# A change to a kernel

A Trainium2 kernel in Tile. Each change is traced through the code before it is run; then its result is given, and at the end why.

## The inputs

From the reference program:

~~~python
kernel_name = 'mk_gnn_resnorm_d2_gnn_r16_c739b2'
~~~

The reference program's inputs, by name, type and shape:

~~~text
x: float32 [6250, 256]
src: int32 [100000]
dst: int32 [100000]
edge_attr_64: float32 [100000, 64]
L0_gnn_W1: float32 [320, 256]
L0_gnn_b1: float32 [256]
L0_gnn_W2: float32 [256, 256]
L0_gnn_b2: float32 [256]
L0_gnn_Wg: float32 [320, 256]
L0_gnn_bg: float32 [256]
L0_gnn_gamma: float32 [256]
L0_gnn_beta: float32 [256]
L1_gnn_W: float32 [256, 256]
L1_gnn_b: float32 [256]
~~~

## The kernel

This version passes the check below. Parts that the changes do not touch are left out, as marked.

~~~python
import math
from contextlib import ExitStack
import numpy as np
import concourse.bass as bass
import concourse.tile as tile
from concourse import mybir
from concourse.bass import ds
from concourse._compat import with_exitstack
F32 = mybir.dt.float32
F32R = mybir.dt.float32r
F16 = mybir.dt.float16
I32 = mybir.dt.int32
U8 = mybir.dt.uint8
AF = mybir.ActivationFunctionType
OP = mybir.AluOpType
AX = mybir.AxisListType
N, E, H, DE = 6250, 100000, 256, 64
NB = 49
NP = NB * 128
NT = 782
EP = NT * 128
NPAIR = NT // 2
NK = (NB + 1) // 2
# ... lines 24 to 29 stand in the diff
CC = (0, 7, 4)
CN = [-(-NB // c) if c else 0 for c in CC]
SETS = ((0, 1), (1, 16), (16, 18))
# ... lines 33 to 39 stand in the diff
            u = (k + 0.5) / E
            v = min(max(u + s * z * math.sqrt(u * (1 - u) / E), 0.0), 1.0)
            if s < 0 and k < z * z:
                v = 0.0
# ... lines 44 to 63 stand in the diff
    t1 = max(t for t in range(NT) if B0[t] < b1) + 1
# ... lines 65 to 113 stand in the diff
class Plan:
    def __init__(self):
        self.clock, self.ready, self.left = {}, {}, 0
    def add(self, eng, us, fn, *after, rank=0, since=0.0):
        t = {"eng": eng, "us": us, "fn": fn, "rank": (rank, self.left), "at": since, "next": [], "wait": 0, "end": None}
        self.left += 1
        for a in after:
            a, lat = a if isinstance(a, tuple) else (a, LAT[eng])
            if a is None:
                continue
            if a["end"] is not None:
                t["at"] = max(t["at"], a["end"] + lat)
            else:
                a["next"].append((t, lat))
                t["wait"] += 1
        if not t["wait"]:
            self.ready.setdefault(eng, []).append(t)
        return t
# ... lines 132 to 155 left out
def gnn_kernel(ctx, tc, x, xT, src, dst, eaT, wx, we, b1g, W2, b2, gamma, beta, WT, bL, win, out):
    nc = tc.nc
    V, SC, PE, PO = nc.vector, nc.scalar, nc.tensor, nc.gpsimd
# ... lines 159 to 165 left out
    def ctile(name, shape, dt=F32):
        return consts.tile(shape, dt, name=name)
    ident = ctile("ident", [128, 128])
    with tc.tile_pool(name="jp", bufs=1) as jpp:
        jp = jpp.tile([128, 128], I32, name="jp")
        PO.iota(jp, pattern=[[1, 128]], base=0, channel_multiplier=-1)
        V.tensor_scalar(ident, jp, 0.0, None, op0=OP.is_equal)
    id16 = ctile("id16", [128, 128], F16)
    V.tensor_copy(id16, ident)
    iot = ctile("iot", [128, 1024], F16)
# ... lines 176 to 197 stand in the diff
    def split(dst_hi, dst_lo, s):
        SC.activation(dst_hi, s, AF.Copy)
# ... lines 200 to 206 left out
        hi = pool.tile(list(raw.shape), F32R, name=name + "h")
        lo = pool.tile(list(raw.shape), F32R, name=name + "l")
# ... lines 209 to 223 left out
    eap = l0.enter_context(tc.tile_pool(name="eap", bufs=2))
# ... lines 225 to 240 left out
        lo = eap.tile([128, CH // 2], F32R, name="eal", bufs=1)
# ... lines 242 to 248 left out
    with tc.tile_pool(name="pwc", bufs=1) as pwc, tc.tile_pool(name="pw", bufs=3) as pw, \
            tc.tile_pool(name="pp", bufs=7, space=bass.MemoryType.PSUM) as pp:
# ... lines 251 to 257 left out
        def prep_split(g):
            n = SIZES[g] * 128
            xh = pw.tile([128, 2, 768], F32R, name="xh")
# ... lines 261 to 269 stand in the diff
        for g in range(3):
# ... lines 271 to 283 stand in the diff
            for c in range(0, n, 512):
                pz = pp.tile([128, 512], F32, name="ps")
                m = min(512, n - c)
                PE.matmul(pz[:, :m], one, row_[:, c:c + m], start=True, stop=True)
                SC.activation(to[:, c:c + m], pz[:, :m], AF.Copy)
        wz = pwc.tile([128, 512], F16, name="wz")
        V.memset(wz, 0.0)
# ... lines 291 to 339 stand in the diff
            lambda: V.scalar_tensor_tensor(c2[:, 1:NS], sh[:, :NS - 1], 1.0, c2[:, 1:NS], op0=OP.add, op1=OP.mult),
# ... lines 341 to 356 stand in the diff
        V.memset(rc, -1.0)
        for g in range(len(SIZES)):
# ... lines 359 to 376 left out
                ps = pp.tile([128, 512], F32, name="ps")
# ... lines 378 to 390 left out
        pz = pp.tile([128, 512], F32, name="ps")
        PE.matmul(pz[:, :1], ones32, badf[:, 0:1], start=True, stop=True)
# ... lines 393 to 411 stand in the diff
        ops = [lambda: V.tensor_scalar(y.bitcast(I32), v.bitcast(I32), -0.5, float(0x5f3759df),
                                       op0=OP.mult, op1=OP.add)]
        for _ in range(3):
# ... lines 415 to 420 left out
        bs = slice(2 * k, 2 * k + n)
# ... lines 422 to 427 left out
        S = [None]
# ... lines 429 to 475 left out
    def hop1_out(plan, b, A, fin, name, *after):
        g = []
        def hi():
            g.append(fin.tile([128, 2, 256], F16, name=name))
            SC.activation(g[0][:, 0, :], A(), AF.Copy, scale=dinv2[:, b:b + 1])
        def lo():
            V.scalar_tensor_tensor(g[0][:, 1, :], A(), dinv2[:, b:b + 1], g[0][:, 0, :], op0=OP.mult, op1=OP.subtract)
            nc.sync.dma_start(T2d[b * 128:(b + 1) * 128, :], g[0].rearrange("p h f -> p (h f)"))
        return plan.add("DVE", 0.4, lo, plan.add("ACT", 0.36, hi, *after))
    def out_loads(pool, fin):
        bLb = row(pool, "bLb", bL)
        hi, lo = (pool.tile([128, 2, 256], F32R, name="wt" + n_) for n_ in "hl")
# ... lines 488 to 492 left out
    def hop2_out(plan, b, A, fin, psp, lane, turn, consts_, pl_free, *after):
        WTh, WTl, bLb = consts_
        M = {}
# ... lines 496 to 533 left out
        for e, us, f in (
                ("DVE", 0.34, lambda: V.reduce_max(sm(0), M["l"], axis=AX.X)),
                ("DVE", 0.07, lambda: V.tensor_scalar(sm(1), sm(0), -1.0, None, op0=OP.mult)),
                ("ACT", 0.5, exps),
                ("ACT", 0.1, lambda: SC.activation(sm(3), sm(2), AF.Ln)),
                ("DVE", 0.07, lambda: V.tensor_add(sm(4), sm(3), sm(0))),
                ("DVE", 0.4, lambda: V.scalar_tensor_tensor(M["y"], M["l"], sm(4), M["x1b"], op0=OP.subtract,
                                                            op1=OP.add)),
                ("DVE", 0.34, lambda: V.bn_stats(M["bn"], M["y"])),
                ("DVE", 0.08, lambda: V.bn_aggr(M["mv"], M["bn"])),
                ("DVE", 0.07, lambda: V.tensor_scalar(sm(5), M["mv"][:, 1:2], EPS, None, op0=OP.add)),
                ("DVE", 0.07, root), *[("DVE", 0.07, lambda: next(M["ops"])())] * 9,
                ("DVE", 0.2, store)):
            t = plan.add(e, us, f, t)
        return read, pl, t
# ... lines 549 to 558 stand in the diff
        def carries(self, i):
            return self.q > 0 and i > 0
# ... lines 561 to 570 left out
                self.ob[t] = self.pools[0].tile([128, NR * self.gm], F16, name="ob", bufs=OB[self.q])
# ... lines 572 to 575 left out
        def build(self, i):
            t0, t1, g = self.G[i]
            self.pb[i] = p = self.pools[1]()
            for c in range(1 if NR * g <= 512 else 2):
# ... lines 580 to 583 left out
                if self.carries(i):
                    k = self.slot(t0)
                    PE.matmul(p[:, c, :(r1 - r0) * g].rearrange("p (r g) -> p r g", g=g)[:, :, 0],
                              self.oa[(t0 - 1) // 4][:, :, (t0 - 1) % 4], self.oc[k // 4][:, r0:r1, k % 4],
# ... lines 588 to 603 stand in the diff
                p = p[:, 0, :NR * g].rearrange("p (r g) -> p r g", g=g)
# ... lines 605 to 611 left out
        def plan(self, P, rank, zeros):
            for i in range(len(self.G)):
# ... lines 614 to 622 left out
                self.done[i] = P.add(e, us, lambda i=i: self.put(i), self.built[i], self.done.get(i - 1),
                                 *[z for c, z in zeros if self.col + first_node(self.q, t0)[1] + g >= c], rank=rank)
        def last_of(self, b):
# ... lines 626 to 632 stand in the diff
        wk = l0.enter_context(tc.tile_pool(name="wk", bufs=3))
        bw = l0.enter_context(tc.tile_pool(name="bw0", bufs=2))
        psp = l0.enter_context(tc.tile_pool(name="psp", bufs=1, space=bass.MemoryType.PSUM))
# ... lines 636 to 645 stand in the diff
        def gather(i):
            pg_t[i] = gat.tile([128, 2, 512], F32, name="pg")
            for j in range(2):
                t = 2 * i + j
                PO.indirect_dma_start(out=pg_t[i][:, j, :], out_offset=None, in_=Pt[:, :],
                                      in_offset=bass.IndirectOffsetOnAxis(ap=srcs[:, t:t + 1], axis=0))
# ... lines 652 to 679 left out
        def stC(i):
            for j in range(2):
                e = slice(j * 128, (j + 1) * 128)
                for a, w in ((hh_t[i], W2h), (hl_t[i], W2h), (hh_t[i], W2l)):
                    for k in range(2):
                        PE.matmul(psC[i % 2][:, j, :], a[:, k, e], w[:, k, :], start=False, stop=True,
                                  skip_group_check=True)
        def msg(i):
            m_t[i] = wk.tile([128, 2, 256], F32, name="m")
            V.tensor_mul(m_t[i], psC[i % 2], g_t[i])
        def msg_hi(i):
            mh_t[i] = wk.tile([128, 2, 256], F16, name="mh")
            SC.activation(mh_t[i], m_t[i], AF.Copy)
# ... lines 693 to 721 stand in the diff
            nc.sync.dma_start(xb_t[k][:, :n, :],
                              x[k * 256:k * 256 + n * 128, :].rearrange("(a p) f -> p a f", p=128))
            xbb_t[k] = fin.tile([128, 2, 256], F32, name="xbb")
            PO.tensor_add(xbb_t[k][:, :n], xb_t[k][:, :n], betb[:, :n])
# ... lines 726 to 762 stand in the diff
                if c[1] == odd:
                    c[1] = next(c[0], None)
                    if c[1] is None:
                        sums.remove(c)
        def fill(ns, upto=None):
            n, all_ = 0, ns > 1e6
            while chains and ns > 0:
                if upto is not None and not any(k <= upto for k, _ in chains):
                    break
                k, c = chains[n % min(2, len(chains))]
                f = c.pop(0)
                if f is None:
                    if not all_:
                        break
                    continue
                f()
                ns -= getattr(f, "ns", 200 if len(chains) < 2 else 130)
# ... lines 780 to 798 stand in the diff
                stA(i)
# ... lines 800 to 807 left out
            if c + 1 < NCHK:
                if o < 2:
                    ea_hi(c + 1, o)
                if o == 2:
# ... lines 812 to 821 stand in the diff
                onehot(i - 1)
            if i < len(low.G):
                low.hots(i)
            fill(900 if len(chains) < 2 else 1300)
            if i < NPAIR:
                relu_lo(i)
# ... lines 828 to 838 stand in the diff
        ap_ = hops.enter_context(tc.tile_pool(name="ap", bufs=1, reuse_waits="tile"))
        A = ap_.tile([128, NR, AW[0]], U8, name="A")
# ... lines 841 to 847 left out
    with hops:
        def hop(h, T):
            with ExitStack() as es:
# ... lines 851 to 910 stand in the diff
                        V.tensor_add(M["a"], psU, gt[:, b, 0, :])
# ... lines 912 to 929 stand in the diff
                    units = [(int(b >= b1), [b]) for b in range(bN)]
# ... lines 931 to 953 left out
                def dense(u, r):
# ... lines 955 to 958 left out
                    for q in range(2):
                        if h == 1:
                            PE.matmul(a, c, gt[:, r, q, :], start=(r == 0 and q == 0), stop=True,
                                      skip_group_check=True)
                        else:
                            for f in range(2):
                                PE.matmul(a[:, f, :128 * len(bl)], gt[:, r, q, f * 128:(f + 1) * 128], c,
                                          start=(r == 0 and q == 0 and f == 0), stop=True, skip_group_check=True)
                    if h == 2 and r == NB - 1:
# ... lines 968 to 974 stand in the diff
                lanes, turns = [None] * 3, [None] * 2
                def o2(b, sums_, read, after):
                    k = len(last2)
                    r = hop2_out(P, b, sums_, fin, psp, k % 3, k % 2, w2, turns[k % 2], after, (lanes[k % 3], 2.5))
# ... lines 979 to 994 stand in the diff
                Dn, Cv, Dt, Dr, k, free, zeroed = {}, {}, {}, {}, None, [], None
                if h == 1:
                    zeros = [(c, P.add("DVE", 1.7, lambda c=c: V.memset(A[:, :, c:min(c + 128, AW[0])].bitcast(I32), 0),
# ... lines 998 to 1035 left out
        with tc.tile_pool(name="bp", bufs=1, space=bass.MemoryType.PSUM) as bp, tc.tile_pool(name="bs", bufs=1) as bs:
# ... lines 1037 to 1059 left out
            def scatter(df, val, dt, parts, with_deg):
                for b in range(NB):
                    S = wk.tile([128, 128], dt, name="xS", bufs=2)
                    V.tensor_scalar(S, iot32, float(128 * b), df, op0=OP.add, op1=OP.is_equal)
                    p = psp.tile([128, 260], F32, name="xps", bufs=2)
                    for q in range(parts):
                        PE.matmul(p[:, :256], S, val[:, q * 256:(q + 1) * 256], start=(q == 0), stop=(q == parts - 1))
                    V.tensor_add(acc[:, b, :], p[:, :256], acc[:, b, :])
                    if with_deg:
                        PE.matmul(p[:, 256:257], S, ones32[:, :1], start=True, stop=True)
                        V.tensor_add(deg[:, b:b + 1], p[:, 256:257], deg[:, b:b + 1])
# ... lines 1071 to 1190 left out
~~~

## The check

Each version is built for the chip and then run in the instruction-level simulator with its race detector on. The run must end, and the outputs must be finite and agree with the reference within bounds. A version can fail by a data race, a semaphore race, a deadlock, NaN or inf, wrong values, a read of memory that it has not written, or a refusal by the build. The simulator fills memory that was never written with NaN and refuses most reads of bytes that still belong to an earlier tile. Tile gives a tile its slot at its first write; tiles of one tag take their slots in the order in which the code first writes them, while other ready work may be reordered; a deadlock over slots is found when the kernel is built.

## Change 1, to the kernel above

~~~diff
--- before.py
+++ after.py
@@ -24,6 +24,8 @@
 CH = 2048
 EPS = 1e-5
 RELOAD, ZP = 4.0, 1024
+WMAX = 64
+GB = (0, 7, 5)
 OB, PB = (4, 4, 2), (1, 2, 1)
 SCALE = 2048.0
 NR = NB + 1
@@ -33,7 +35,7 @@
 NDS = (None, SETS[1][1], SETS[2][1])
 def node_windows():
     z = 4.5
-    lo, hi, gs, g2 = [], [], [], []
+    lo, hi = [], []
     for t in range(NT):
         k0, k1 = t * 128, min((t + 1) * 128, E) - 1
         def q(k, s):
@@ -44,20 +46,19 @@
             return int(N * v * v)
         lo.append(max(q(k0, -1) - 1, 0))
         hi.append(min(q(k1, 1) + 2, N))
-        du = 127 / E * (1 + 5 / math.sqrt(127))
-        u0 = min((k0 + 0.5) / E + z * math.sqrt(k0 / E * (1 - k0 / E) / E), 1.0)
-        gs.append(int(N * ((u0 + du) ** 2 - u0 ** 2)) + 2)
-        if t % 2:
-            du = 255 / E * (1 + 5 / math.sqrt(255))
-            g2.append(int(N * ((u0 + du) ** 2 - u0 ** 2)) + 2)
     for t in range(1, NT):
         lo[t] = max(lo[t], lo[t - 1])
         hi[t] = max(hi[t], hi[t - 1])
-    return lo, hi, gs, g2
-LO, HI, GS, GS2 = node_windows()
+    return lo, hi
+def span(t, n):
+    k = t * 128
+    u = min((k + 0.5) / E + 4.5 * math.sqrt(k / E * (1 - k / E) / E), 1.0)
+    m = n * 128 - 1
+    return int(N * ((u + m / E * (1 + 5 / math.sqrt(m))) ** 2 - u ** 2)) + 2
+LO, HI = node_windows()
 B0 = [a // 128 for a in LO]
 B1 = [(a - 1) // 128 for a in HI]
-assert B0[0] == 0 and B1[-1] == NB - 1 and all(B0[t] - B0[t - 1] < 2 for t in range(1, NT))
+assert B0[0] == 0 and B1[-1] == NB - 1
 TILES, SLOT = [], [0]
 for b0, b1 in SETS:
     t0 = min(t for t in range(NT) if B1[t] >= b0) // 2 * 2
@@ -65,49 +66,63 @@
     TILES.append((t0, t0 + (t1 - t0 + 3) // 4 * 4))
     SLOT.append(SLOT[-1] + TILES[-1][1] - t0)
 NS, NTS = SLOT[-1], (TILES[-1][1] + 3) // 4 * 4
-T2 = 2 * sum(NR * g <= 512 for g in GS2)
-GROUPS = [[(t, t + 2, GS2[t // 2]) for t in range(t0, min(T2, t1), 2)] +
-          [(t, t + 1, GS[t]) for t in range(max(t0, T2), t1)] for t0, t1 in TILES]
+NA = NS + NT
+T2 = 2 * sum(NR * span(t, 2) <= 512 for t in range(0, NT, 2))
+GROUPS = [[(t, t + 2, span(t, 2)) for t in range(t0, min(T2, t1), 2)] +
+          [(t, t + 1, span(t, 1)) for t in range(max(t0, T2), t1)] for t0, t1 in TILES]
 GM = [max(g for _, _, g in G) for G in GROUPS]
+WG = []
+while not WG or WG[-1][1] < NT:
+    t = WG[-1][1] if WG else 0
+    n = 16
+    while n > 2 and (t + n > NT or span(t, n) > WMAX):
+        n //= 2
+    WG.append((t, t + n, span(t, n)))
+GROUPS.append(WG)
+WIN = [i for i, (t0, t1, _) in enumerate(WG) for _ in range(t0, t1)]
+WB = [B0[t0] for t0, _, _ in WG]
+TOUCH = [range(B0[t0], min((HI[t0] + g - 2) // 128, NB - 1) + 1) for t0, _, g in WG]
+LASTG = {b: max(i for i, r in enumerate(TOUCH) if b in r) for b in range(NB)}
+assert all(t.stop - t.start <= 3 for t in TOUCH) and len(set(LASTG.values())) == NB
 AW = (((SETS[1][1] - SETS[1][0]) * 128 + max(GM[1:]) + 3) // 4 * 4, (SETS[0][1] * 128 + GM[0] + 3) // 4 * 4)
-assert TILES[0][1] <= T2 and max(NS, NTS) <= NT and NR * max(GM) <= 1024
+assert TILES[0][1] <= T2 and max(NS, NTS) <= NT and NR * max(GM) <= 1024 and 3 * max(g for _, _, g in WG) < 255
+TILES.append((0, NT))
+SLOT.append(NA)
+GAT = [sum(map(len, GROUPS[:q])) for q in range(5)]
 def first_node(s, t0):
+    if s == 3:
+        return LO[t0] - 128 * B0[t0], HI[t0] - 1 - 128 * B0[t0]
     a, z = SETS[s][0] * 128, SETS[s][1] * 128
     return min(max(LO[t0], a), z) - a, max(min(HI[t0] - 1, z), a) - a
+def cuts(G):
+    return [i for i in range(len(G)) if not i or G[i][1] - G[i][0] != G[i - 1][1] - G[i - 1][0]] + [len(G)]
 def register_loads(s):
     G, r = GROUPS[s], []
-    cuts = sorted({0, sum(t1 - t0 == 2 for t0, t1, _ in G), len(G)})
-    for a, z in zip(cuts, cuts[1:]):
+    for a, z in zip(cuts(G), cuts(G)[1:]):
         for i in range(a, z, 8):
-            f = [first_node(s, G[j][0]) for j in range(i, min(i + 8, z))]
+            j = range(i, min(i + 8, z))
+            f = [first_node(s, G[k][0]) for k in j]
             m = max(hi - lo for lo, hi in f)
-            r.append((i, i + len(f), m, [max(min(lo, (SETS[s][1] - SETS[s][0]) * 128 - m), 0) for lo, _ in f]))
+            room = [3 * 128 - G[k][2] if s == 3 else (SETS[s][1] - SETS[s][0]) * 128 for k in j]
+            r.append((i, i + len(f), m, [max(min(lo, n - m), 0) for (lo, hi), n in zip(f, room)]))
     return r
-LOADS = [register_loads(s) for s in range(3)]
-def pieces(t, first=0):
-    b = max(B0[t], first)
-    a, z = max(LO[t], 128 * b) - 128 * b, HI[t] - 128 * b
-    s = 128 * (b - B0[t])
-    assert z <= 384
-    if z > 255:
-        return [(b, a, 128, s + a), (b + 1, 0, z - 128, s + 128)]
-    return [(b, a, z, s + a)]
+LOADS = [register_loads(s) for s in range(4)]
 def window_table():
-    w = np.zeros((9, NT), np.float16)
-    w[0] = [128.0 * b for b in B0]
-    w[1] = [a - 128.0 * b for a, b in zip(LO, B0)]
-    w[2] = [a - 128.0 * b for a, b in zip(HI, B0)]
+    w = np.zeros((6, NA), np.float16)
     for q, G in enumerate(GROUPS):
-        w[4, SLOT[q]:SLOT[q + 1]] = SETS[q][0] * 128
-        w[5, SLOT[q]:SLOT[q + 1]] = (SETS[q][1] - SETS[q][0]) * 128
-        for t0, t1, g in G:
+        if q < 3:
+            w[1, SLOT[q]:SLOT[q + 1]] = SETS[q][0] * 128
+            w[2, SLOT[q]:SLOT[q + 1]] = (SETS[q][1] - SETS[q][0]) * 128
+        for i, (t0, t1, g) in enumerate(G):
             k = SLOT[q] + t0 - TILES[q][0]
-            w[3, k:k + t1 - t0] = g
-            w[6, k:k + t1 - t0], w[7, k:k + t1 - t0] = first_node(q, t0)
+            w[0, k:k + t1 - t0] = g
+            w[3, k:k + t1 - t0], w[4, k:k + t1 - t0] = first_node(q, t0)
+            if q == 3:
+                w[1, k:k + t1 - t0] = 128 * B0[t0]
         for i0, i1, _, base in LOADS[q]:
             for i in range(i0, i1):
-                w[8, SLOT[q] + G[i][0] - TILES[q][0]] = base[i - i0]
-    assert w[1:4].max() <= 2048 and w[5:].max() <= 2048
+                w[5, SLOT[q] + G[i][0] - TILES[q][0]] = base[i - i0]
+    assert w[[0, 2, 3, 4, 5]].max() <= 2048
     return w
 def rows(ap, n):
     return bass.AP(tensor=ap.tensor, offset=ap.offset, ap=[[0, 128], [1, n]])
@@ -176,22 +191,21 @@
     PO.iota(iot, pattern=[[1, 1024]], base=0, channel_multiplier=0, allow_small_or_imprecise_dtypes=True)
     iot4 = ctile("iot4", [128, 128, 4], F16)
     PO.iota(iot4, pattern=[[1, 128], [0, 4]], base=0, channel_multiplier=0, allow_small_or_imprecise_dtypes=True)
-    ones16 = ctile("ones16", [128, 1], F16)
+    ones16 = ctile("ones16", [128, 128], F16)
     V.memset(ones16, 1.0)
     ones32 = ctile("ones32", [128, 128])
     V.memset(ones32, 1.0)
     srcs = ctile("srcs", [128, NT], I32)
-    rel = ctile("rel", [128, NT])
+    rel = ctile("rel", [128, NT], F16)
     lof = ctile("lof", [128, NTS], F16)
     rr = ctile("rr", [128, NS])
     rc = ctile("rc", [128, NS], F16)
-    wI = ctile("wI", [1, NS], I32)
+    wI = ctile("wI", [1, GAT[-1]], I32)
     bad = ctile("bad", [128, 1], I32)
     badf = ctile("badf", [128, 3])
     okf = ctile("okf", [128, 1])
     asum = ctile("asum", [128, NDS[1] * CN[1] + (NDS[2] - NDS[1] + 1) // 2 * CN[2]])
     A0 = ctile("A0", [128, NR, AW[1]], U8)
-    dinv = ctile("dinv", [128, NB])
     dinvs = ctile("dinvs", [128, NB])
     dinv2 = ctile("dinv2", [128, NB])
     dinvu = ctile("dinvu", [128, NB])
@@ -261,9 +275,10 @@
             xl = pw.tile([128, 2, 768], F32R, name="xl")
             split(xh[:, :, :n], xl[:, :, :n], st[g][:, :, :n])
             st[g] = xh, xl
-        winr = pwc.tile([1, 9 * NT], F16, name="winr")
+        winr = pwc.tile([1, 6 * NA], F16, name="winr")
         nc.sync.dma_start(winr, win.rearrange("a n -> (a n)").unsqueeze(0))
-        fsi = pwc.tile([1, NS], I32, name="fsi")
+        wr = pwc.tile([1, NA], F32, name="wr")
+        fsi = wr.bitcast(I32)
         for q, (t0, t1) in enumerate(TILES):
             nc.sync.dma_start(fsi[:, SLOT[q]:SLOT[q + 1]], dst[0:1, t0:t1])
         wxr = wraw(pwc, "wx", wx, 2, 512)
@@ -271,13 +286,12 @@
             prep_load(g)
         b1gb = pwc.tile([128, 512], F32, name="b1gb")
         nc.sync.dma_start(b1gb, rows(b1g, 512))
-        dsti = pwc.tile([128, NT], I32, name="dsti")
-        PO.dma_start(dsti, dst)
         PO.dma_start(srcs, src)
-        dsi = pwc.tile([128, NS], I32, name="dsi")
+        dS = pwc.tile([128, NA], F32, name="dS")
+        dsi = dS.bitcast(I32)
         for q, (t0, t1) in enumerate(TILES):
             PO.dma_start(dsi[:, SLOT[q]:SLOT[q + 1]], dst[:, t0:t1])
-        winb = pwc.tile([128, 6, NT], F16, name="winb")
+        winb = pwc.tile([128, 3, NA], F16, name="winb")
         one = pwc.tile([1, 128], F16, name="one")
         V.memset(one, 1.0)
         def spread(to, row_, n):
@@ -291,49 +305,50 @@
         pz = pp.tile([128, 512], F32, name="ps")
         for _ in range(12):
             PE.matmul(pz, wz[:, :128], wz, start=True, stop=True)
-        spread(winb.rearrange("p a n -> p (a n)"), winr, 6 * NT)
+        spread(winb.rearrange("p a n -> p (a n)"), winr, 3 * NA)
         Wxh, Wxl = wsplit(pwc, "wx", wxr)
         prep_split(0)
         prep_split(1)
-        dstf = pwc.tile([128, NT], F32, name="dstf")
         c1 = pwc.tile([128, NT], F32, name="c1")
         c2 = pwc.tile([128, NT], F32, name="c2")
-        wf = pwc.tile([128, NS], F32, name="wf")
-        wr = pwc.tile([1, NS], F32, name="wr")
-        wh = pwc.tile([1, NS], F16, name="wh")
+        wf = pwc.tile([128, NA], F32, name="wf")
+        wh = pwc.tile([1, NA], F16, name="wh")
         ind = pwc.tile([128, NS], F32, name="ind")
-        dS = pwc.tile([128, NS], F32, name="dS")
         sh = pwc.tile([128, NS], F32, name="sh")
         si = pwc.tile([128, NS], I32, name="si")
         assert E - (NT - 1) * 128 == 32
         def wrow(k):
-            return winr[:, k * NT:k * NT + NS]
+            return winr[:, k * NA:(k + 1) * NA]
         V.tensor_copy(wr, fsi)
-        V.tensor_sub(wr, wr, wrow(4))
-        for q, G in enumerate(GROUPS):
-            n = sum(t1 - t0 == 2 for t0, t1, _ in G)
-            if n:
-                w2 = wr[:, SLOT[q]:SLOT[q] + 2 * n].rearrange("p (t two) -> p t two", two=2)
-                V.tensor_copy(w2[:, :, 1], w2[:, :, 0])
-        V.tensor_tensor(wr, wr, wrow(6), op=OP.max)
-        V.tensor_tensor(wr, wr, wrow(7), op=OP.min)
-        V.tensor_tensor(wI, wr, wrow(8), op=OP.subtract)
+        V.tensor_sub(wr, wr, wrow(1))
+        def runs():
+            for q, G in enumerate(GROUPS):
+                for a, z in zip(cuts(G), cuts(G)[1:]):
+                    yield SLOT[q] + G[a][0] - TILES[q][0], G[a][1] - G[a][0], z - a, GAT[q] + a
+        for k, n, m, _ in runs():
+            if n > 1:
+                w2 = wr[:, k:k + n * m].rearrange("p (t n) -> p t n", n=n)
+                V.tensor_copy(w2[:, :, 1:], w2[:, :, 0:1].to_broadcast([1, m, n - 1]))
+        V.tensor_tensor(wr, wr, wrow(3), op=OP.max)
+        V.tensor_tensor(wr, wr, wrow(4), op=OP.min)
+        for k, n, m, g in runs():
+            V.tensor_tensor(wI[:, g:g + m], wr[:, k:k + n * m:n], wrow(5)[:, k:k + n * m:n], op=OP.subtract)
         V.tensor_copy(wh, wr)
-        spread(wf, wh, NS)
+        spread(wf, wh, NA)
         PO.tensor_copy(dS, dsi)
-        PO.tensor_sub(dS, dS, winb[:, 4, :NS])
-        PO.tensor_copy(dstf, dsti)
-        PO.tensor_sub(rel, dstf, winb[:, 0, :])
-        PO.tensor_sub(c1, rel, winb[:, 1, :])
-        PO.tensor_scalar(c1, c1, 0.0, None, op0=OP.is_lt)
-        PO.tensor_sub(c2, rel, winb[:, 2, :])
-        PO.tensor_scalar(c2, c2, 0.0, None, op0=OP.is_ge)
-        PO.tensor_add(c1, c1, c2)
+        PO.tensor_sub(dS, dS, winb[:, 1, :])
+        PO.tensor_sub(dS[:, NS:], dS[:, NS:], wf[:, NS:])
+        PO.tensor_copy(rel, dS[:, NS:])
+        PO.tensor_scalar(c1, dS[:, NS:], 0.0, None, op0=OP.is_lt)
+        PO.tensor_sub(dS[:, NS:], dS[:, NS:], winb[:, 0, NS:])
+        PO.tensor_scalar(dS[:, NS:], dS[:, NS:], 0.0, None, op0=OP.is_ge)
+        PO.tensor_add(c1, c1, dS[:, NS:])
         for p0, p1 in ((32, 64), (64, 128)):
             PO.memset(c1[p0:p1, NT - 1:], 0.0)
+        wfs, dSs = wf[:, :NS], dS[:, :NS]
         places = [
-            lambda: V.tensor_tensor(c2[:, 1:NS], dS[:, :NS - 1], wf[:, 1:], op=OP.is_equal),
-            lambda: V.tensor_tensor(wf, dS, wf, op=OP.subtract),
+            lambda: V.tensor_tensor(c2[:, 1:NS], dSs[:, :NS - 1], wfs[:, 1:], op=OP.is_equal),
+            lambda: V.tensor_tensor(wfs, dSs, wfs, op=OP.subtract),
             *[lambda q=q: V.tensor_single_scalar(si[:, SLOT[q]:SLOT[q + 1]], srcs[:, TILES[q][0]:TILES[q][1]], 7,
                                                  op=OP.logical_shift_right) for q in range(len(SETS))],
             lambda: V.tensor_copy(sh, si),
@@ -341,16 +356,16 @@
             lambda: V.tensor_scalar(rc[:, 1:], c2[:, 1:NS], -1.0, None, op0=OP.add),
             lambda: V.tensor_single_scalar(si[:, :NTS], srcs[:, :NTS], 127, op=OP.bitwise_and),
             lambda: V.tensor_copy(lof, si[:, :NTS]),
-            lambda: V.tensor_tensor(ind, dS, winb[:, 5, :NS], op=OP.is_lt),
-            lambda: V.scalar_tensor_tensor(ind, dS, 0.0, ind, op0=OP.is_ge, op1=OP.mult),
+            lambda: V.tensor_tensor(ind, dSs, winb[:, 2, :NS], op=OP.is_lt),
+            lambda: V.scalar_tensor_tensor(ind, dSs, 0.0, ind, op0=OP.is_ge, op1=OP.mult),
             lambda: V.reduce_sum(badf[:, 2:3], ind, axis=AX.X),
-            lambda: V.tensor_tensor(c2[:, :NS], wf, winb[:, 3, :NS], op=OP.is_ge),
-            lambda: V.scalar_tensor_tensor(c2[:, :NS], wf, 0.0, c2[:, :NS], op0=OP.is_lt, op1=OP.add),
+            lambda: V.tensor_tensor(c2[:, :NS], wfs, winb[:, 0, :NS], op=OP.is_ge),
+            lambda: V.scalar_tensor_tensor(c2[:, :NS], wfs, 0.0, c2[:, :NS], op0=OP.is_lt, op1=OP.add),
             lambda: V.tensor_mul(c2[:, :NS], c2[:, :NS], ind),
             lambda: V.tensor_add(c1[:, :NS], c1[:, :NS], c2[:, :NS]),
             lambda: V.reduce_sum(badf[:, 0:1], c1, axis=AX.X),
-            lambda: V.tensor_mul(rr, sh, winb[:, 3, :NS]),
-            lambda: V.tensor_add(rr, rr, wf),
+            lambda: V.tensor_mul(rr, sh, winb[:, 0, :NS]),
+            lambda: V.tensor_add(rr, rr, wfs),
             lambda: V.scalar_tensor_tensor(rr, rr, 1.0, ind, op0=OP.add, op1=OP.mult),
             lambda: V.tensor_scalar(rr, rr, -1.0, None, op0=OP.add),
         ]
@@ -393,19 +408,42 @@
         V.tensor_scalar(okf, pz[:, :1], 0.0, None, op0=OP.is_equal)
     gtp = ctx.enter_context(tc.tile_pool(name="gtp", bufs=1, side="right"))
     gt = gtp.tile([128, NB, 2, 256], F16, name="gt")
-    def scatter_plan(first):
-        seen, plan = set(), []
-        for t in range(NT):
-            plan.append([])
-            for b, a, z, s_ in pieces(t, first) if B1[t] >= first else ():
-                if b not in seen:
-                    s_, a, z = s_ - a, 0, 255
-                plan[t].append((b, a, z, s_, b not in seen))
-                assert len(plan[t]) == 1 or plan[t][0][2] == 128
-                seen.add(b)
-        return plan
-    def LAST_OF(plan, b):
-        return max(t for t in range(NT) if any(p[0] == b for p in plan[t]))
+    def onehots(S, pool, t):
+        if t in S:
+            return
+        a, z, w = WG[WIN[t]]
+        n = min(4, z - a)
+        o = pool.tile([128, 4 * WMAX], F16, name="S", bufs=3)[:, :n * w].rearrange("p (w n) -> p w n", n=n)
+        V.tensor_tensor(o, iot4[:, :w, :n], rel[:, t:t + n].unsqueeze(1).to_broadcast([128, w, n]), op=OP.is_equal)
+        for i in range(n):
+            S[t + i] = o[:, :, i]
+    class Firsts:
+        def __init__(self, q, engine):
+            self.q, self.engine, self.v = q, engine, {}
+        def get(self, i):
+            if i not in self.v:
+                i0, i1, m, base = next(r for r in LOADS[self.q] if r[0] <= i < r[1])
+                v = nc.values_load_multi_w_load_instructions(
+                    wI[0:1, GAT[self.q] + i0:GAT[self.q] + i1], engines=[self.engine], min_val=0, max_val=m,
+                    skip_runtime_bounds_check_because="clamped on the chip")[1]
+                self.v = {j: (v_, b_, m) for j, v_, b_ in zip(range(i0, i1), v, base)}
+            return self.v[i]
+    class Ring:
+        def __init__(self, pool, planes):
+            self.t = pool.tile([128, planes, 6 * 128], F32, name="ring")
+            self.planes, self.first = planes, Firsts(3, mybir.EngineType.DVE)
+            V.memset(self.t, 0.0)
+        def add(self, i, ps):
+            v, b, m = self.first.get(i)
+            w = WG[i][2]
+            b += WB[i] % 4 * 128
+            a = self.t[:, :, b:b + m + w][:, :, ds(v, w)]
+            V.tensor_tensor(a, ps[:, :self.planes * w].rearrange("p (a w) -> p a w", w=w), a, op=OP.add)
+        def parts(self, b):
+            return [self.t[:, :, k * 128:(k + 1) * 128] for k in range(b % 4, 6, 4)]
+        def clear(self, b, eng):
+            for p in self.parts(b):
+                eng.memset(p, 0.0)
     def rsqrt(pool, v, n, tag, bufs=None):
         y = pool.tile([128, n], F32, name=tag + "y", bufs=bufs)
         t = pool.tile([128, n], F32, name=tag + "t", bufs=bufs)
@@ -549,10 +587,10 @@
     class Counts:
         def __init__(self, q, A, col, pools):
             self.q, self.A, self.col, self.pools = q, A, col, pools
-            self.oa, self.oc, self.ob, self.pb, self.v = {}, {}, {}, {}, []
+            self.oa, self.oc, self.ob, self.pb = {}, {}, {}, {}
             self.G = GROUPS[q]
             self.gm = max(g for _, _, g in self.G)
-            self.loads = list(LOADS[q])
+            self.first = Firsts(q, mybir.EngineType.DVE if q == 0 else mybir.EngineType.Activation)
             self.built, self.done, self.owner = {}, {}, []
         def slot(self, t):
             return SLOT[self.q] + t - TILES[self.q][0]
@@ -588,16 +626,8 @@
                               start=False, stop=True, skip_group_check=True)
         def put(self, i):
             t0, t1, g = self.G[i]
-            if not self.v:
-                i0, i1, m, base = self.loads.pop(0)
-                assert i0 == i
-                k = [self.slot(self.G[j][0]) for j in range(i0, i1)]
-                e = mybir.EngineType.DVE if self.q == 0 else mybir.EngineType.Activation
-                v = nc.values_load_multi_w_load_instructions(
-                    wI[0:1, k[0]:k[-1] + 1:t1 - t0], engines=[e], min_val=0, max_val=m,
-                    skip_runtime_bounds_check_because="clamped on the chip")[1]
-                self.v = [(v_, self.col + b_, m) for v_, b_ in zip(v, base)]
-            v, lo, m = self.v.pop(0)
+            v, lo, m = self.first.get(i)
+            lo += self.col
             a = self.A[:, :, lo:lo + m + g][:, :, ds(v, g)]
             p = self.pb.pop(i)
             if NR * g <= 512:
@@ -626,7 +656,7 @@
             return max(j for j, (t0, _, _) in enumerate(self.G) if first_node(self.q, t0)[0] < 128 * (b + 1))
     hops = ExitStack()
     psA = hops.enter_context(tc.tile_pool(name="psA", bufs=1, space=bass.MemoryType.PSUM))
-    acc = [psA.tile([128, 2, 256], F32, name=f"acc{i}") for i in range(2)]
+    acc = [psA.tile([128, 512], F32, name=f"acc{i}") for i in range(2)]
     with tc.tile_pool(name="fin1", bufs=1, side="right") as fin1, tc.tile_pool(name="fin", bufs=3, side="right") as fin:
         gamb = row(fin1, "gamb", gamma)
         gat = l0.enter_context(tc.tile_pool(name="gat", bufs=6))
@@ -636,10 +666,8 @@
         psH = [psp.tile([128, 2, 256], F32, name=f"psH{i}") for i in range(2)]
         psG = [psp.tile([128, 2, 256], F32, name=f"psG{i}") for i in range(2)]
         psC = [psp.tile([128, 2, 256], F32, name=f"psC{i}") for i in range(2)]
-        crs = [fin.tile([128, 2, 128], F32, name=f"cr{i}", bufs=1) for i in range(2)]
-        for c_ in crs:
-            V.memset(c_, 0.0)
-        pg_t, S_t, hh_t, hl_t, g_t, m_t, mh_t, ml_t, xb_t, xbb_t, o_t, dg_t, dc_t = ({} for _ in range(13))
+        ring = Ring(fin1, 3)
+        pg_t, S_t, hh_t, hl_t, g_t, m_t, mh_t, ml_t, xb_t, xbb_t, o_t, dg_t = ({} for _ in range(12))
         sent = set()
         for b_ in (*psG, *psC):
             PE.matmul(b_.rearrange("p a n -> p (a n)"), Wel[:, 0, :128], Wel[:, 0, :], start=True, stop=True)
@@ -693,29 +721,20 @@
         def msg_lo(i):
             ml_t[i] = wk.tile([128, 2, 256], F16, name="ml")
             V.tensor_sub(ml_t[i], m_t[i], mh_t[i])
-        parts = scatter_plan(0)
         def onehot(i):
-            S_t[i] = wk.tile([128, 2, 384], F16, name="S")
+            onehots(S_t, wk, 2 * i)
+        bank = [0 if t0 < 2 * len(GROUPS[0]) + 8 else i % 2 for i, (t0, _, _) in enumerate(WG)]
+        def stF(i):
+            g = WIN[2 * i]
+            w, p = WG[g][2], acc[bank[g]]
             for j in range(2):
-                t = 2 * i + j
-                n = max(-(-(s_ + z - a) // 128) * 128 for _, a, z, s_, _ in parts[t])
-                V.tensor_scalar(S_t[i][:, j, :n], iot[:, :n], rel[:, t:t + 1], None, op0=OP.is_equal)
-        def stF(i):
-            for j in range(2):
-                t = 2 * i + j
-                for b, a, z, s_, first in parts[t]:
-                    assert b < 2 or b - 2 in sent
-                    halves = [h for h in range(2) if a < 128 * (h + 1) and z > 128 * h]
-                    for m in (mh_t[i], ml_t[i]):
-                        for h in range(2):
-                            PE.matmul(acc[b % 2][:, h, a:z], m[:, j, h * 128:(h + 1) * 128],
-                                      S_t[i][:, j, s_:s_ + z - a], start=first, stop=True, skip_group_check=True)
-                            first = False
-                        for h in halves:
-                            o = s_ - a + 128 * h
-                            PE.matmul(acc[b % 2][:, h, 255:], S_t[i][:, j, o:o + 128], ones16, start=False,
-                                      stop=True, skip_group_check=True)
-                        halves = []
+                first = 2 * i + j == WG[g][0]
+                for m in (mh_t[i], ml_t[i]):
+                    for h in range(2):
+                        PE.matmul(p[:, h * w:(h + 1) * w], m[:, j, h * 128:(h + 1) * 128], S_t[2 * i + j],
+                                  start=first, stop=True, skip_group_check=True)
+                        first = False
+                PE.matmul(p[:, 2 * w:3 * w], ones16, S_t[2 * i + j], start=False, stop=True, skip_group_check=True)
         def x_load(k):
             n = min(2, NB - 2 * k)
             xb_t[k] = fin.tile([128, 2, 256], F32, name="xb")
@@ -726,37 +745,30 @@
             o_t[k] = fin.tile([128, 2, 256], F32, name="o")
         def block_sum(b):
             k, c = divmod(b, 2)
-            bs = fin.tile([128, 2, 128], F32, name="bs", bufs=2)
-            A = acc[b % 2]
             if c == 0:
                 dg_t[k] = fin.tile([128, 2], F32, name="dg")
-            if b:
-                V.tensor_add(bs, A[:, :, :128], crs[(b - 1) % 2])
-                V.tensor_add(dg_t[k][:, c:c + 1], A[:, 0, 255:], dc_t[b - 1])
-            else:
-                V.tensor_copy(bs, A[:, :, :128])
-                V.tensor_copy(dg_t[k][:, c:c + 1], A[:, 0, 255:])
-            if b < NB - 1:
-                dc_t[b] = fin.tile([128, 1], F32, name="dc")
-                V.tensor_copy(dc_t[b], A[:, 1, 255:])
+            A = ring.parts(b)
+            if len(A) > 1:
+                bs = fin.tile([128, 3, 128], F32, name="bs", bufs=1)
+                V.tensor_add(bs, *A)
+                A = [bs]
+            yield False
+            t = now[0]
+            p = acc[bank[WIN[t]] ^ (t + 1 < WG[WIN[t]][1])]
+            for h in range(2):
+                PE.matmul(p[:, 256 + h * 128:256 + (h + 1) * 128], A[0][:, h], ident, is_transpose=True,
+                          start=(h == 0), stop=True, skip_group_check=True)
+            PE.matmul(p[:, 255:256], A[0][:, 2], ident[:, :1], start=False, stop=True, skip_group_check=True)
             yield True
-            if b < NB - 1:
-                SC.activation(crs[b % 2][:, :, :127], A[:, :, 128:255], AF.Copy)
-            yield True
-            SC.activation(A[:, 0], xb_t[k][:, c], AF.Copy)
-            yield True
-            yield False
-            for h in range(2):
-                PE.matmul(A[:, 0, h * 128:(h + 1) * 128], bs[:, h], ident, is_transpose=True, start=False,
-                          stop=True, skip_group_check=True)
-            yield True
-            SC.activation(o_t[k][:, c], A[:, 0], AF.Copy)
+            V.tensor_tensor(o_t[k][:, c], p[:, 256:], xb_t[k][:, c], op=OP.add)
+            V.tensor_copy(dg_t[k][:, c:c + 1], p[:, 255:256])
+            ring.clear(b, PO)
             sent.add(b)
             if c or b == NB - 1:
                 chains.append((k, finalize_pair(k, o_t[k], xbb_t[k], dg_t[k][:, :c + 1], gamb, fin)))
-        done = {}
-        for b in range(NB):
-            done.setdefault(LAST_OF(parts, b) // 2, []).append(b)
+        whole = {(t1 - 1) // 2: i for i, (_, t1, _) in enumerate(WG)}
+        done = {(WG[i][1] - 1) // 2: b for b, i in LASTG.items()}
+        now = [0]
         chains, sums = [], []
         def sum_step(odd):
             for c in list(sums):
@@ -780,19 +792,18 @@
                 chains[:] = [x_ for x_ in chains if x_[1]]
                 n += 1
         V.memset(A0.bitcast(I32), 0)
-        low = Counts(0, A0, 0, (bw, lambda: acc[1].rearrange("p a n -> p (a n)").unsqueeze(1)))
-        assert all(p[0] == 0 for q in parts[:2 * len(low.G) - 4] for p in q)
+        low = Counts(0, A0, 0, (bw, lambda: acc[1].unsqueeze(1)))
         PF = 5
         ea_load(1)
         for i in range(PF):
             gather(i)
         pre_gate(0)
         pre_gate(1)
-        for i in range(NPAIR + 3):
-            for b in done.get(i + 2, []):
-                if b % 2 == 0:
-                    fill(1e9, b // 2 - 3)
-                    x_load(b // 2)
+        for i in range(NPAIR + 4):
+            b = done.get(i + 2, 1)
+            if b % 2 == 0:
+                fill(1e9, b // 2 - 3)
+                x_load(b // 2)
             if i + PF < NPAIR:
                 gather(i + PF)
             if i < NPAIR:
@@ -812,10 +823,17 @@
                     ea_lo(c + 1)
                     if c + 2 < NCHK:
                         ea_load(c + 2)
+            if i - 4 in whole:
+                g = whole[i - 4]
+                assert all(b < 4 or b - 4 in sent for b in TOUCH[g])
+                ring.add(g, acc[bank[g]])
             sum_step(True)
+            if i - 4 in done:
+                c = block_sum(done[i - 4])
+                sums.append([c, next(c)])
             if 2 <= i < len(low.G) + 2:
                 low.put(i - 2)
-            if 3 <= i:
+            if 3 <= i < NPAIR + 3:
                 msg_lo(i - 3)
             if 1 <= i <= NPAIR:
                 stC(i - 1)
@@ -828,11 +846,9 @@
             if 1 <= i <= NPAIR:
                 msg(i - 1)
             sum_step(False)
-            if 3 <= i:
+            if 3 <= i < NPAIR + 3:
                 stF(i - 3)
-                for b in done.get(i - 3, []):
-                    c = block_sum(b)
-                    sums.append([c, next(c)])
+                now[0] = 2 * (i - 3) + 1
             if 1 <= i < len(low.G) + 1:
                 low.build(i - 1)
         l0.close()
@@ -851,60 +867,52 @@
                 bw = es.enter_context(tc.tile_pool(name=f"bw{h}", bufs=4 - h))
                 bps = es.enter_context(tc.tile_pool(name=f"bps{h}", bufs=3 - h, space=bass.MemoryType.PSUM))
                 cw = Counts(h, A, A2 * (h - 1), (bw, lambda: bps.tile([128, 2, 512], F32, name="pb")))
-                gat = es.enter_context(tc.tile_pool(name=f"hg{h}", bufs=7))
+                gat = es.enter_context(tc.tile_pool(name=f"hg{h}", bufs=GB[h]))
                 sp = es.enter_context(tc.tile_pool(name=f"hs{h}", bufs=4))
                 fin = es.enter_context(tc.tile_pool(name=f"hf{h}", bufs=2))
                 psp = es.enter_context(tc.tile_pool(name=f"hp{h}", bufs=1, space=bass.MemoryType.PSUM))
                 NDh = NDS[h]
                 TL = min(t for t in range(NT) if B1[t] >= NDh)
-                NL = NT - TL
-                parts = scatter_plan(NDh)
-                SW = max(max(p[3] + p[2] - p[1] for p in q) - min(p[3] for p in q) for q in parts if q)
-                LASTB = {b: LAST_OF(parts, b) for b in range(NDh, NB)}
+                G0 = WIN[TL]
+                last = {b: i for b, i in LASTG.items() if i >= G0}
+                LAST = {i: b for b, i in last.items()}
                 if h == 1:
                     accE, psU = (psp.tile([128, 256], F32, name=n_) for n_ in ("accE", "psU"))
-                crs = [fin.tile([128, 2, 128], F32, name=f"cr{i}", bufs=1) for i in range(2)]
-                for c_ in crs:
-                    V.memset(c_, 0.0)
+                ring = Ring(es.enter_context(tc.tile_pool(name=f"hr{h}", bufs=1)), 2)
                 Gt, S, cv, accD = ({} for _ in range(4))
                 def gather(t):
                     Gt[t] = gat.tile([128, 512], F16, name="G")
                     PO.indirect_dma_start(out=Gt[t], out_offset=None, in_=T[:, :],
                                           in_offset=bass.IndirectOffsetOnAxis(ap=srcs[:, t:t + 1], axis=0))
-                def onehot(t):
-                    m = min(p[3] for p in parts[t])
-                    n = max(p[3] + p[2] - p[1] for p in parts[t])
-                    S[t] = sp.tile([128, SW], F16, name="S16", bufs=5), m
-                    V.tensor_scalar(S[t][0][:, :n - m], iot[:, m:n], rel[:, t:t + 1], None, op0=OP.is_equal)
                 def scatter(t):
-                    for b, a, z, s_, first in parts[t]:
-                        s_ -= S[t][1]
+                    i = WIN[t]
+                    w, first = WG[i][2], t == max(WG[i][0], TL)
+                    for q in range(2):
+                        for f in range(2):
+                            PE.matmul(acc[i % 2][:, f * w:(f + 1) * w],
+                                      Gt[t][:, q * 256 + f * 128:q * 256 + (f + 1) * 128],
+                                      S[t], start=first, stop=True, skip_group_check=True)
+                            first = False
+                    if h == 2 and t == WG[i][1] - 1 and LAST.get(i, -1) >= NDh:
                         for q in range(2):
                             for f in range(2):
-                                PE.matmul(acc[b % 2][:, f, a:z], Gt[t][:, q * 256 + f * 128:q * 256 + (f + 1) * 128],
-                                          S[t][0][:, s_:s_ + z - a], start=first, stop=True, skip_group_check=True)
-                                first = False
+                                PE.matmul(acc[i % 2][:, 256 + f * 128:256 + (f + 1) * 128],
+                                          gt[:, LAST[i], q, f * 128:(f + 1) * 128], id16,
+                                          start=False, stop=True, skip_group_check=True)
                 def block_out(b, after):
-                    A, M = acc[b % 2], {}
-                    def s0():
-                        M["bs"] = fin.tile([128, 2, 128], F32, name="bs", bufs=3 - h)
-                        if b > NDh:
-                            V.tensor_add(M["bs"], A[:, :, :128], crs[(b - 1) % 2])
-                        else:
-                            V.tensor_copy(M["bs"], A[:, :, :128])
-                        if h == 2:
+                    A, M = ring.parts(b), {}
+                    def bs(x, y):
+                        if "bs" not in M:
+                            M["bs"] = fin.tile([128, 2, 128], F32, name="bs", bufs=3 - h)
+                        V.tensor_add(M["bs"], M["bs"] if x is None else x, y)
+                        if h == 2 and y is A[-1]:
                             o2(b, M["bs"], used[b], t0)
-                    def s0b():
-                        SC.activation(crs[b % 2][:, :, :127], A[:, :, 128:255], AF.Copy)
-                    def self2():
-                        for q in range(2):
-                            for f in range(2):
-                                PE.matmul(A[:, f, :128], gt[:, b, q, f * 128:(f + 1) * 128], id16,
-                                          start=False, stop=True, skip_group_check=True)
+                    def clear():
+                        ring.clear(b, V)
                     def s1():
-                        psT = psU
+                        a = M["bs"] if M else A[0]
                         for f in range(2):
-                            PE.matmul(psT[:, f * 128:(f + 1) * 128], M["bs"][:, f], ident, is_transpose=True,
+                            PE.matmul(psU[:, f * 128:(f + 1) * 128], a[:, f], ident, is_transpose=True,
                                       start=(f == 0), stop=True, skip_group_check=True)
                     def s2():
                         M["a"] = fin.tile([128, 256], F32, name="a")
@@ -912,18 +920,21 @@
                     def s3():
                         V.tensor_add(M["a"], M["a"], gt[:, b, 1, :])
                     if h == 2:
-                        after = P.add("PE", 0.23, self2, (after, 0.0))
-                    t0 = P.add("DVE", 0.34, s0, after, carry.get(b - 1), used.get(b - 3 + h))
-                    t1 = None
-                    if b < NB - 1:
-                        t1 = P.add("ACT", 0.31, s0b, after, drained.get(b - 1, (None,))[0])
-                    carry[b], drained[b] = t1, (t0, t1)
-                    if h == 2:
+                        p = acc[last[b] % 2][:, 256:].rearrange("p (a n) -> p a n", n=128)
+                        t0 = P.add("DVE", 0.34, lambda: bs(p, A[0]), after, used.get(b - 1))
+                        if len(A) > 1:
+                            t0 = P.add("DVE", 0.34, lambda: bs(None, A[1]), t0)
+                        cleared[b] = P.add("DVE", 0.2 * len(A), clear, t0)
                         used[b] = P.event()
-                    else:
-                        used[b] = t = P.add("PE", 0.22, s1, t0, sums_.get(b - 1))
-                        sums_[b] = t = P.add("DVE", 0.34, s2, t, outs.get(b - 2))
-                        outs[b] = hop1_out(P, b, lambda: M["a"], fin, "g2", P.add("DVE", 0.34, s3, t), outs.get(b - 2))
+                        return t0
+                    t0 = after
+                    if len(A) > 1:
+                        t0 = P.add("DVE", 0.34, lambda: bs(*A), after, used.get(b - 2))
+                    used[b] = t = P.add("PE", 0.22, s1, t0, sums_.get(b - 1))
+                    cleared[b] = P.add("DVE", 0.2 * len(A), clear, t0 if len(A) > 1 else t)
+                    sums_[b] = t = P.add("DVE", 0.34, s2, t, outs.get(b - 2))
+                    outs[b] = hop1_out(P, b, lambda: M["a"], fin, "g2", P.add("DVE", 0.34, s3, t), outs.get(b - 2))
+                    return t0
                 UB, CVB = h, 5 - h
                 b1, bN = SETS[1]
                 if h == 1:
@@ -968,7 +979,7 @@
                         for i, b in enumerate(bl):
                             o2(b, a[:, :, i * 128:(i + 1) * 128], free[u], Dt[u])
                 P = Plan()
-                carry, drained, used, sums_, outs, last2 = {}, {}, {}, {}, {}, []
+                used, sums_, outs, cleared, last2 = {}, {}, {}, {}, []
                 if h == 2:
                     w2 = out_loads(es.enter_context(tc.tile_pool(name="hw", bufs=1)), fin)
                     SC.preload_act_table_set("natural_log_exp_and_others")
@@ -979,16 +990,26 @@
                     turns[k % 2], lanes[k % 3] = r[1:]
                     last2.append(b)
                     P.wait_for(read, r[0])
-                F, G_, O_ = {}, {}, {}
+                F, G_, O_, added, drained = {}, {}, {}, {}, {}
                 for t in range(TL, NT):
-                    G_[t] = P.add("POOL", 1.04, lambda t=t: gather(t), F.get(t - 7), (G_.get(t - 1), 0.0))
-                    O_[t] = P.add("DVE", 0.17, lambda t=t: onehot(t), F.get(t - 5), (O_.get(t - 1), 0.0), rank=1)
-                    pre = [drained[p[0] - 2] for p in parts[t] if p[4] and p[0] - 2 in drained]
-                    F[t] = P.add("PE", 0.23, lambda t=t: scatter(t), (G_[t], 2.2), O_[t], (F.get(t - 1), 0.0),
-                                 *[x_ for p in pre for x_ in p], rank=1)
-                    for b in range(NDh, NB):
-                        if LASTB[b] == t:
-                            block_out(b, F[t])
+                    i = WIN[t]
+                    w = WG[i][2]
+                    G_[t] = P.add("POOL", 1.04, lambda t=t: gather(t), F.get(t - GB[h]), (G_.get(t - 1), 0.0))
+                    n = min(4, WG[i][1] - WG[i][0])
+                    O_[t] = O_[t - 1] if t > max(TL, WG[i][0]) and (t - WG[i][0]) % n else P.add(
+                        "DVE", 0.06 + n * w * 0.53e-3, lambda t=t: onehots(S, sp, t - (t - WG[WIN[t]][0]) % 4),
+                        F.get(t - 9), (O_.get(t - 1), 0.0), rank=1)
+                    pre = [added.get(i - 2), drained.get(i - 2)] if t == max(WG[i][0], TL) else []
+                    F[t] = P.add("PE", 0.01 + max(w, 60) * 1.67e-3, lambda t=t: scatter(t), (G_[t], 2.2), O_[t],
+                                 (F.get(t - 1), 0.0), *pre, rank=1)
+                    if t == WG[i][1] - 1:
+                        added[i] = k = P.add("DVE", 0.07 + w * 2.1e-3, lambda i=i: ring.add(i, acc[i % 2]), F[t],
+                                             *[cleared.get(b - 4) for b in TOUCH[i]])
+                        b = LAST.get(i, -1)
+                        if b >= NDh:
+                            drained[i] = block_out(b, k)
+                        elif b >= 0:
+                            cleared[b] = P.add("DVE", 0.2 * len(ring.parts(b)), lambda b=b: ring.clear(b, V), k)
                 def reload(c):
                     nc.sync.dma_start(gt[:, c * 7:(c + 1) * 7].rearrange("p a h f -> p a (h f)"),
                                       T2d[c * 896:(c + 1) * 896, :].rearrange("(a p) f -> p a f", p=128))
~~~

### Trace

1. Hunks in order.
 - Constants and host tables: `WMAX`, `GB`, `WG` (groups of 16/8/4/2 tiles), `TOUCH`, `LASTG`, a fourth entry in `GROUPS`, `TILES`, `LOADS` and a fifth in `SLOT`; `win` becomes 6 x `NA`.
 - Consts: `ones16` [128,128], `rel` F16, `wI` `GAT[-1]` wide, `dinv` removed.
 - Prep: `fsi`/`dsi` become bitcasts of `wr`/`dS`; `winb` has 3 rows.
 - `onehots`, `Firsts`, `Ring` replace `pieces` and `scatter_plan`; `Counts.put` takes its register from `Firsts`.
 - Layer 1: `acc` is [128,512]; tag "S" holds 4 tiles; `ring` has 3 planes; `block_sum` transposes into `acc` columns 255 to 511; one more loop trip.
 - Hops: a 2-plane `Ring`; `scatter` per group; `bs`, `clear`; `added`, `cleared`, `drained` in the plan.

2. Group sizes. `span(t, 16)`: m = 2047, m/E·(1+5/45.2) ≈ 0.0227, so w ≈ 284u + 5 and 16 tiles hold to u ≈ 0.2. For n = 8, w ≈ 148u; for 4, 78u; for 2, 42u, at most about 44. So w ≤ 64 and `3 * max(g) < 255` holds (192). Starts stay even, and multiples of 4 until size-2 groups begin near tile 600.

3. Table indices. `SLOT` is [0, s1, s2, NS, NA], so `SLOT[3]:SLOT[4]` is the new part and `fsi[:, NS:NA]` gets `dst[0:1, 0:782]`. `NTS` is computed before the append. `GAT` has five entries, so `GAT[3]+i` lies in `wI`. `wr[:, k:k+n*m:n]` gives m elements for m groups. All of `wI` is written by `runs()` over four `GROUPS`.

4. In-place conversion. `V.tensor_copy(wr, fsi)` reads int32 and writes fp32 at identical addresses. The Trainium skill warns of partial overlap with two ports; here each element overwrites only itself. Values clamped to 2048 or below survive `wh` in F16; `128*B0` is a multiple of 128 and exact in F16. Closed.

5. `rel` is `dS - 128*B0 - wf`, copied to F16. Rounding appears only beyond 2048, far from one-hot indices below 64. The padding value of `dst` is set in an unseen part.

6. Ring bounds. Columns start at `b + WB[i]%4*128`. `base ≤ 384 - g - m` and WB%4 ≤ 3 give an end ≤ 384+384 = 768 = 6·128. A block b owns slots b%4 and b%4+4 when below 6; a group at WB%4 = 3 touching three blocks writes 3, 4, 5, which `range(b % 4, 6, 4)` reads back for b%4 = 0 and 1. Near block 48 the window can reach slots of "block 49", aliasing 45, and `TOUCH` omits that. One-hot columns there are zero because dst < N, so zero is added by an in-order DVE read-modify-write. Closed.

7. One-hot slots in layer 1. `onehot(i-1)` calls `onehots(S_t, wk, 2*(i-1))`. With n = 4, every second call allocates. With n = 2, pairs i-1, i-2, i-3 live in three slots, and `stF(i-4)` was emitted the trip before. Fits.

8. Accumulation of a group in layer 1. The first matmul carries start on columns 0..w; the skill's PSUM page says the whole bank's bits are cleared, so the later ones at w..2w and 2w..3w overwrite once, then add. The `ones16` matmul is issued once per tile, outside the `m` loop, so the degree counts once.

9. Bank reuse. Early groups all use `acc[0]`. Group end at pair p: `ring.add` runs at i = p+4; the next group's first `stF(p+1)` also at i = p+4, but later in the body. The read precedes the overwrite. `low` uses `acc[1]` until i = len+1. Block 0's last group (tiles 112 to 127) ends at pair 63, so its sum starts at i = 67, after `low` (about 60 groups).

10. Does the transpose's start clear an open group? At `sum_step(False)` in trip i, `now[0] = 2*(i-4)+1`, the last tile of the finished group, so the xor is 0 and the bank is that closed group's, already added. Group 8 (tile 128) uses bank 0 as well, and its start comes before the read of `p[:, 256:]` in trip i+1. Only bits are cleared, not data, by the same page; its writes stay in columns below 192. The values survive.

11. Degree extraction. `PE.matmul(p[:, 255:256], A[0][:, 2], ident[:, :1])` yields row 0 of plane 2 transposed, which is the count since `ones16` puts it on every partition. Its bit is clear from the h = 0 start, so it overwrites. `V.tensor_tensor(o_t..., p, xb)` has one PSUM operand; `ring.clear(b, PO)` touches SBUF only.

12. Last trip. i = NPAIR+3 handles pair 390: `ring.add`, `block_sum`, transposes. The final step comes in the drain after `l0.close()`, left out; the old code also left sums pending there. `ring`, `fin` and `acc` lie outside `l0`.

13. Hop scatter. `first` is `t == max(WG[i][0], TL)`, so a group entered at TL starts properly. The h = 2 self matmuls write columns 256+ with start=False on bits cleared by the group's start; q = 0 overwrites, q = 1 adds. `2w ≤ 128` leaves no overlap. `pre` holds `added[i-2]` and `drained[i-2]`; for h = 2 the first `bs(p, A[0])` precedes `drained`.

14. Could a ring slot be added to before it is cleared? `added[i]` waits on `cleared[b-4]` for `TOUCH[i]`. Blocks below NDh are cleared in the `elif`. For h = 1, one-part blocks clear after the transpose, two-part ones after the sum.

15. `bs` identity: `y is A[-1]` is true on the only call for one part and on the second for two; `t0` is read late as the final task. `used.get(b-1)` with one buffer and `b-2` with two match `bufs=3 - h`.

16. Do three S slots deadlock in the hops? For n = 4 `F.get(t-9)` is exact. For n = 2 it lets onehot(t) be emitted before scatter(t-5), so its first write waits for a slot. Scatter(t-5) needs an older one-hot, a gather and `added`, which is ready DVE work that may pass the blocked write. No cycle.

17. Space. With NS ≈ 514 and NA ≈ 1296, `pwc` changes by under 0.5 KiB and the consts fall about 1.6 KiB. Layer 1 gains 9216 for the ring and loses about 2048 (`crs`), 512 (`bs`) and 3072 (S). Hop 2 gains 6144 and loses 2048 of gathers, 2048 of `crs` and some S. Growth is small; the total cannot be formed.

18. Unseen users of changed names: `dense` indexes `a[:, f, ...]`, and where `a` comes from is left out; likewise any use of `dinv`. DVE now holds two sets of up to eight registers in layer 1. Nothing printed contradicts these.

19. Weighing. No printed line yields a fault. The riskiest access is the transpose into a group's bank, closed by `now[0]` and by `ring.add` preceding it. Remaining doubt is space, registers and left-out users. The forecast is that it passes.

Verdict before the run: it passes the check (chance of passing: 74 in 100).

### Result

The version deadlocked.

~~~text
DeadlockException: Deadlock detected!
Tile S_31633 (needed by I-31634, InstTensorTensor from kernel.py::417) is waiting for a slot of tag 'S' (without tag= or offset=, a tile's tag is its name) of pool 'hs1' (bufs=3); all of that tag's slots are held by S_31491, S_31539, S_31591.
Tile G_31839 (needed by I-31842, InstDMACopy from kernel.py::885) is waiting for a slot of tag 'G' (without tag= or offset=, a tile's tag is its name) of pool 'hg1' (bufs=7); all of that tag's slots are held by G_31621, G_31646, G_31670, G_31709, G_31731, G_31779, G_31809.
If the tiles on a line above must be live at the same time, raise bufs= for their tag or give some of them another tag.
  line 1208, in kernel: with tile.TileContext(nc) as tc:
~~~

## Trying a fix

In hop 1's pool `hs1`, `S_31633` needs a fourth slot while three one-hots are held; in `hg1`, `G_31839` waits behind seven unfinished gathers. The held S numbers lie 48 and 52 apart, which suggests two-tile groups. There S(t) takes the slot of S(t-6), last read by scatter(t-5), yet the changed line lets it be issued after `F.get(t - 9)`. So it can precede scatters t-8 to t-5 in the code. Scatter(t-5) or an earlier one also needs `ring.add` from two groups back, likely queued on DVE behind the blocked write; step 16 let it pass. A repair must issue S(t) after its slot's last scatter. The distance is 2n+1: 9 for n = 4, 5 for n = 2. More buffers would cost space; `G` is already exact with `GB[h]`.

~~~diff
--- before.py
+++ after.py
@@ -999,5 +999,5 @@
                     O_[t] = O_[t - 1] if t > max(TL, WG[i][0]) and (t - WG[i][0]) % n else P.add(
                         "DVE", 0.06 + n * w * 0.53e-3, lambda t=t: onehots(S, sp, t - (t - WG[WIN[t]][0]) % 4),
-                        F.get(t - 9), (O_.get(t - 1), 0.0), rank=1)
+                        F.get(t - 2 * n - 1), (O_.get(t - 1), 0.0), rank=1)
                     pre = [added.get(i - 2), drained.get(i - 2)] if t == max(WG[i][0], TL) else []
                     F[t] = P.add("PE", 0.01 + max(w, 60) * 1.67e-3, lambda t=t: scatter(t), (G_[t], 2.2), O_[t],
~~~

For n = 2 the third one-hot back ends at t-5, for n = 4 at t-9; where sizes change from 4 to 2, t-5 is only stricter. No first write of `S` then stands before the reads that free its slot, and gathers keep their own exact distance. No space is added. The plan gains no cycle, since scatter(t-5) never needs one-hot t. Hop 2, its PSUM reads and the values were not reached by the first run, so a hidden fault remains possible. Chance of passing: 66 in 100.

The patched version passed the check.

The run confirms that issuing `S` after its slot's last scatter removes the deadlock, and that hop 2 and the values pass the check; the patched version was not run on a chip. It does not show which edge closed the wait. The patch cures the fault. With two-tile groups it gives up one-hots issued further ahead. "Seven unfinished gathers" is false: the message names tiles that hold slots, which are kept for their scatters.

## Why change 1 failed

The deciding rule is that a tile's first write waits until a slot of its tag is released, so under `tc.manual_schedule()`, as here, where each engine issues in the order written, it should be issued after the last reader of that slot. That wait comes from how Tile gives out slots, and the message shows it. Before the change, `F.get(t - 5)` matched `bufs=5` with one tile per slot: the slot wanted at t was that of t-5, whose scatter had been issued.

On a chip. The build stops while the instructions are being ordered, so no program exists and nothing reaches a chip.

The trace in hindsight. Step 16 went wrong. It found the mismatch, "For n = 2 it lets onehot(t) be emitted before scatter(t-5), so its first write waits for a slot", then closed it with "`added`, which is ready DVE work that may pass the blocked write. No cycle." That `ring.add` would overtake the blocked write was assumed. The sum was there to do: F(t-9) with two tiles per slot can leave the one-hots of t-8, t-6, t-4, t-2 and t live. That asks for five slots, and three were given. Step 19 then left slots out of its remaining doubts.

Step 7 holds for layer 1, where the previous trip has already issued `stF(i-4)`; its count does not carry over to the hops. Step 17's fall of 1.6 KiB in the consts is too large: `rel` and `dinv` give back 1760 bytes, but `ones16` takes 254 and `wI` grows too, which leaves less than 1.5 KiB. Nothing in the failure turns on it.

To carry over. When a change makes one tile serve a varying number of steps, count for the smallest number how many tiles the issue wait (here `F.get(t-9)`) lets be live, and compare that with `bufs`. If an allocation is issued before the last reader of the slot it needs, do not rely on reordering to break the wait.
